# Scaling the first tile of gathered source rows on the vector engine, with the edge scale computed earlier in setup and the scaling semaphore split in two

A Trainium2 kernel in raw Bass, reviewed for correctness before it was run.

## The reference

~~~python
import numpy as np
import jax
import jax.numpy as jnp
def _softmax(x, axis=-1):
    return jax.nn.softmax(x, axis=axis)
def _gelu(x):
    return jax.nn.gelu(x, approximate=True)
def _silu(x):
    return jax.nn.silu(x)
def _sigmoid(x):
    return jax.nn.sigmoid(x)
def _layernorm(x, axis=-1, eps=1e-05):
    m = jnp.mean(x, axis=axis, keepdims=True)
    v = jnp.var(x, axis=axis, keepdims=True)
    return (x - m) / jnp.sqrt(v + eps)
def _scatter_add(tgt, idx, src, axis=0):
    return tgt.at[idx].add(src)
def _segment_sum(src, seg, n):
    return jax.ops.segment_sum(src, seg, n)
kernel_name = 'mk_gnn_resnorm_d2_gnn_r64_18499d'
def setup_inputs(seed: int=0):
    np.random.seed(seed)
    _w = jnp.asarray
    def _rec_inputs():
        import jax
        import jax.numpy as jnp
        _gk = jax.random.key(seed)
        x = -0.000202 + 1 * jax.random.normal(jax.random.fold_in(_gk, 1), (50000, 128), jnp.float32)
        src = jax.random.randint(jax.random.fold_in(_gk, 2), (12500,), 0, 50000, jnp.int32)
        dst = jnp.minimum((50000 * jax.random.uniform(jax.random.fold_in(_gk, 3), (12500,)) ** 2.0).astype(jnp.int32), 49999)
        _o = jnp.argsort(dst, stable=True)
        src = src[_o]
        dst = dst[_o]
        edge_type_16 = jax.random.randint(jax.random.fold_in(_gk, 12), (12500,), 0, 16, jnp.int32)
        edge_weight = jax.random.uniform(jax.random.fold_in(_gk, 13), (12500,), jnp.float32, 0.0, 0.999998)
        return (x, src, dst, edge_type_16, edge_weight)
    x, src, dst, edge_type_16, edge_weight = _rec_inputs()
    def _L0_gnn_setup():
        import jax, jax.numpy as jnp
        import numpy as np
        N = 50000
        E = 9375
        C_IN = 128
        C_OUT = 128
        LN_EPS = 1e-05
        def layer_norm(h, gamma, beta):
            mu = jnp.mean(h, axis=-1, keepdims=True)
            var = jnp.var(h, axis=-1, keepdims=True)
            return (h - mu) * jax.lax.rsqrt(var + LN_EPS) * gamma + beta
        key = jax.random.key(seed)
        ks = jax.random.split(key, 8)
        x = jax.random.normal(ks[0], (N, C_IN), dtype=jnp.float32)
        edge_index = jax.random.randint(ks[1], (2, E), 0, N, dtype=jnp.int64)
        edge_weight = jax.random.uniform(ks[2], (E,), dtype=jnp.float32)
        lim1 = 1.0 / np.sqrt(C_IN)
        pool_w = jax.random.uniform(ks[3], (C_IN, C_IN), minval=-lim1, maxval=lim1, dtype=jnp.float32)
        pool_b = jax.random.uniform(ks[4], (C_IN,), minval=-lim1, maxval=lim1, dtype=jnp.float32)
        lim2 = 1.0 / np.sqrt(2 * C_IN)
        final_w = jax.random.uniform(ks[5], (2 * C_IN, C_OUT), minval=-lim2, maxval=lim2, dtype=jnp.float32)
        final_b = jax.random.uniform(ks[6], (C_OUT,), minval=-lim2, maxval=lim2, dtype=jnp.float32)
        return {'x': x, 'edge_index': edge_index, 'edge_weight': edge_weight, 'pool_w': pool_w, 'pool_b': pool_b, 'ln_pool_g': jnp.ones((C_IN,), jnp.float32), 'ln_pool_b': jnp.zeros((C_IN,), jnp.float32), 'final_w': final_w, 'final_b': final_b, 'ln_final_g': jnp.ones((C_OUT,), jnp.float32), 'ln_final_b': jnp.zeros((C_OUT,), jnp.float32), 'coeff_raw': jnp.float32(0.5)}
    _L0_gnn_all = _L0_gnn_setup()
    _L0_gnn_in = {k: v for k, v in _L0_gnn_all.items() if k in ('pool_w', 'pool_b', 'ln_pool_g', 'ln_pool_b', 'final_w', 'final_b', 'ln_final_g', 'ln_final_b', 'coeff_raw')}
    del _L0_gnn_all
    def _L1_gnn_setup():
        import jax, jax.numpy as jnp
        import numpy as np
        N = 100000
        E = 25000
        IN_CH = 128
        OUT_CH = 128
        NUM_REL = 16
        NUM_BASES = 8
        key = jax.random.key(seed)
        k1, k2, k3, k4, k5, k6 = jax.random.split(key, 6)
        x = jax.random.normal(k1, (N, IN_CH), dtype=jnp.float32)
        edge_index = jax.random.randint(k2, (2, E), 0, N, dtype=jnp.int64)
        edge_type = jax.random.randint(k3, (E,), 0, NUM_REL, dtype=jnp.int64)
        wscale = np.sqrt(6.0 / (IN_CH + OUT_CH)).astype(np.float32)
        weight = jax.random.uniform(k4, (NUM_BASES + 1, IN_CH, OUT_CH), dtype=jnp.float32, minval=-wscale, maxval=wscale)
        cscale = np.sqrt(6.0 / (NUM_REL + NUM_BASES)).astype(np.float32)
        comp = jax.random.uniform(k5, (NUM_REL, NUM_BASES), dtype=jnp.float32, minval=-cscale, maxval=cscale)
        bias = jnp.zeros((OUT_CH,), dtype=jnp.float32)
        return {'x': x, 'weight': weight, 'comp': comp, 'bias': bias, 'edge_index': edge_index, 'edge_type': edge_type, 'num_nodes': N}
    _L1_gnn_all = _L1_gnn_setup()
    _L1_gnn_in = {k: v for k, v in _L1_gnn_all.items() if k in ('weight', 'comp', 'bias')}
    del _L1_gnn_all
    return {'x': x, 'src': src, 'dst': dst, 'edge_type_16': edge_type_16, 'edge_weight': edge_weight, 'L0_gnn_pool_w': _L0_gnn_in['pool_w'], 'L0_gnn_pool_b': _L0_gnn_in['pool_b'], 'L0_gnn_ln_pool_g': _L0_gnn_in['ln_pool_g'], 'L0_gnn_ln_pool_b': _L0_gnn_in['ln_pool_b'], 'L0_gnn_final_w': _L0_gnn_in['final_w'], 'L0_gnn_final_b': _L0_gnn_in['final_b'], 'L0_gnn_ln_final_g': _L0_gnn_in['ln_final_g'], 'L0_gnn_ln_final_b': _L0_gnn_in['ln_final_b'], 'L0_gnn_coeff_raw': _L0_gnn_in['coeff_raw'], 'L1_gnn_weight': _L1_gnn_in['weight'], 'L1_gnn_comp': _L1_gnn_in['comp'], 'L1_gnn_bias': _L1_gnn_in['bias']}
def reference(x, src, dst, edge_type_16, edge_weight, L0_gnn_pool_w, L0_gnn_pool_b, L0_gnn_ln_pool_g, L0_gnn_ln_pool_b, L0_gnn_final_w, L0_gnn_final_b, L0_gnn_ln_final_g, L0_gnn_ln_final_b, L0_gnn_coeff_raw, L1_gnn_weight, L1_gnn_comp, L1_gnn_bias):
    import jax
    import jax.numpy as jnp
    def _L0_gnn_ref(x, edge_index, edge_weight, pool_w, pool_b, ln_pool_g, ln_pool_b, final_w, final_b, ln_final_g, ln_final_b, coeff_raw):
        import jax, jax.numpy as jnp
        import numpy as np
        N = 50000
        E = 9375
        C_IN = 128
        C_OUT = 128
        LN_EPS = 1e-05
        def layer_norm(h, gamma, beta):
            mu = jnp.mean(h, axis=-1, keepdims=True)
            var = jnp.var(h, axis=-1, keepdims=True)
            return (h - mu) * jax.lax.rsqrt(var + LN_EPS) * gamma + beta
        src, dst = (edge_index[0], edge_index[1])
        coeff = jax.nn.softplus(coeff_raw)
        edge_features = x[src] * (1.0 + coeff * edge_weight[:, None])
        pooled = edge_features @ pool_w + pool_b
        pooled = jax.nn.relu(layer_norm(pooled, ln_pool_g, ln_pool_b))
        aggregate = jax.ops.segment_max(pooled, dst, num_segments=x.shape[0])
        aggregate = jnp.maximum(aggregate, 0.0)
        h = jnp.concatenate([x, aggregate], axis=-1)
        h = h @ final_w + final_b
        return jax.nn.relu(layer_norm(h, ln_final_g, ln_final_b))
    def _L1_gnn_ref(x, weight, comp, bias, edge_index, edge_type, num_nodes):
        import jax, jax.numpy as jnp
        import numpy as np
        N = 100000
        E = 25000
        IN_CH = 128
        OUT_CH = 128
        NUM_REL = 16
        NUM_BASES = 8
        src = edge_index[0]
        dst = edge_index[1]
        num_bases = comp.shape[1]
        coeff = comp[edge_type]
        msg = x[src]
        aggs = [jax.ops.segment_sum(msg * coeff[:, b:b + 1], dst, num_segments=num_nodes) for b in range(num_bases)]
        agg = jnp.stack(aggs, axis=1)
        deg = jax.ops.segment_sum(jnp.ones((src.shape[0],), dtype=x.dtype), dst, num_segments=num_nodes)
        agg = agg / jnp.maximum(deg, 1.0)[:, None, None]
        feat = jnp.concatenate([agg.reshape(num_nodes, -1), x], axis=1)
        out = feat @ weight.reshape(-1, weight.shape[-1]) + bias
        return out
    edge_index = jnp.stack([src, dst])
    x = _layernorm(x + _L0_gnn_ref(x, edge_index, edge_weight, L0_gnn_pool_w, L0_gnn_pool_b, L0_gnn_ln_pool_g, L0_gnn_ln_pool_b, L0_gnn_final_w, L0_gnn_final_b, L0_gnn_ln_final_g, L0_gnn_ln_final_b, L0_gnn_coeff_raw), axis=-1)
    x = _layernorm(x + _L1_gnn_ref(x, L1_gnn_weight, L1_gnn_comp, L1_gnn_bias, edge_index, edge_type_16, 50000), axis=-1)
    return x
_drawn_inputs = setup_inputs
def setup_inputs(seed=0):
    import zlib
    import numpy as np
    out = dict(_drawn_inputs(seed))
    spreads = {'L0_gnn_ln_pool_g': (1.0, 0.2),
     'L0_gnn_ln_pool_b': (0.0, 0.62),
     'L0_gnn_ln_final_g': (1.0, 0.2),
     'L0_gnn_ln_final_b': (0.0, 0.1),
     'L1_gnn_bias': (0.0, 0.1)}
    factors = {'edge_weight': 8.0, 'L0_gnn_pool_b': 5.554}
    for name, (base, spread) in spreads.items():
        noise = np.random.default_rng([zlib.crc32(name.encode()), seed]).standard_normal(out[name].shape)
        drawn = base * np.exp(spread * noise) if base else spread * noise
        out[name] = jnp.asarray(drawn.astype(out[name].dtype))
    for name, factor in factors.items():
        out[name] = (out[name] * factor).astype(out[name].dtype)
    return out
~~~

## The kernel before

This version passed the check below.

Parts that the change does not touch are left out, as marked.

~~~python
from contextlib import ExitStack
import concourse.bass as bass
from concourse import mybir
P = 128
CH = 4
SRC = CH
NB = 8
REL = 16
PARTS = 3
LN_EPS = 1e-5
SKIP = 1 << 20
SLOTS = 4
UNROLL = 2 * SLOTS
TYPE_TILES = 2 * SLOTS
PAIR = 2
ALU = mybir.AluOpType
ACT = mybir.ActivationFunctionType
F32 = mybir.dt.float32
BF16 = mybir.dt.bfloat16
I32 = mybir.dt.int32
U32 = mybir.dt.uint32
U8 = mybir.dt.uint8
AX_X = mybir.AxisListType.X
# ... lines 24 to 27 left out
class Chain:
# ... lines 29 to 36 left out
    def link(self, ins):
        self.need(self.mark(ins))
def run_steps(eng, plan, step, chain=None, marks=()):
    marks = list(marks)
    for first, last, unrolled in plan:
# ... lines 42 to 56 left out
def gnn_kernel(nc, x, src_cols, dst_cols, dst_next_cols, dst_rows, dst_prev_rows, type_line,
               weight_cols, pool_w, pool_b, ln_pool_g, ln_pool_b, final_w, final_b, ln_final_g, ln_final_b,
               coeff_raw, weight, comp, bias, out):
    N, D = x.shape
    TILES = src_cols.shape[1]
    EP = TILES * P
    ROWS = CH * P
    DENSE = -(-N // ROWS)
    TAIL = (N - (DENSE - 1) * ROWS) // CH
    EDGE = -(-TILES // CH)
    GROUPS = DENSE + EDGE
    LAST_TILES = TILES - (EDGE - 1) * CH
    PAIRS = TILES // PAIR
    assert DENSE == TILES and D == P and (N - (DENSE - 1) * ROWS) % CH == 0 and TILES % PAIR == 0
    LAST_A = GROUPS + 6
    LOOP_A = 3 * SLOTS
    LOOP_A_END = LOOP_A + (DENSE - 2 - LOOP_A) // UNROLL * UNROLL
    LOOP_E = -(-(DENSE + 7) // SLOTS) * SLOTS
    LOOP_E_END = LOOP_E + (GROUPS - 1 - LOOP_E) // SLOTS * SLOTS
    PLAN_A = [(0, LOOP_A - 1, 0), (LOOP_A, LOOP_A_END - 1, UNROLL), (LOOP_A_END, LOOP_E - 1, 0),
              (LOOP_E, LOOP_E_END - 1, SLOTS), (LOOP_E_END, LAST_A, 0)]
    LAST_C = PAIRS + 3
    LOOP_C = 2 * SLOTS
    LOOP_C_END = LOOP_C + (PAIRS - 2 - LOOP_C) // UNROLL * UNROLL
    PLAN_C = [(0, LOOP_C - 1, 0), (LOOP_C, LOOP_C_END - 1, UNROLL), (LOOP_C_END, LAST_C, 0)]
    x1_table = nc.dram_tensor("x1_table", [N, D], F32).ap()
    mask_line = nc.dram_tensor("mask_line", [1, TILES * P], U8).ap()
    x_dst_table = nc.dram_tensor("x_dst_table", [P, TILES * D], F32).ap()
    with ExitStack() as ctx:
        def sb(name, shape, dt=F32):
            return ctx.enter_context(nc.sbuf_tensor(name, shape, dt))
        def sem(name):
            return ctx.enter_context(nc.semaphore(name))
# ... lines 90 to 105 left out
        ones_sq = sb("ones_sq", [P, P])
        soft = sb("soft", [P, 7])
        src_i = sb("src_i", [P, TILES], I32)
        dst_i = sb("dst_i", [P, TILES], I32)
        dst_n = sb("dst_n", [P, TILES], I32)
        scat_i = sb("scat_i", [P, TILES], I32)
        same_next = sb("same_next", [P, TILES])
        e_scale = sb("e_scale", [P, TILES])
        e_weight = sb("e_weight", [P, TILES])
        inv_deg = sb("inv_deg", [P, TILES])
        same_prev = sb("same_prev", [P, EP], U8)
# ... lines 117 to 121 left out
        same_rows = sb("same_rows", [TILES, P], U8)
        rows = sb("rows", [P, SLOTS, CH + 1, D])
        x_dst = sb("x_dst", [P, SLOTS, D])
        xT = sb("xT", [P, 2, CH + 1, D])
# ... lines 126 to 137 left out
        x1 = work[:, 0:2 * CH, :].rearrange("p (b c) d -> p b c d", b=2)
        x1T = work[:, 2 * CH:4 * CH, :].rearrange("p (b c) d -> p b c d", b=2)
        hn = work[:, 4 * CH:8 * CH, :].rearrange("p (b c) d -> p b c d", b=4)
        agg_line = agg_all[:, :, :].rearrange("p t d -> p (t d)")
        types = y_root[0:PARTS * REL, 24 * D:24 * D + TYPE_TILES * P].bitcast(I32)
        def bias_rows(k, n):
            return y_root[0:PARTS, (12 + 2 * k) * D:(12 + 2 * k + n) * D].rearrange("p (v d) -> p v d", v=n)
        def bias_halves(k, n):
            return y_root[0:PARTS, (20 + k) * D:(20 + k) * D + n * D // 2].bitcast(BF16).rearrange("p (v d) -> p v d", v=n)
        seg = agg_now[0:TILES, :, :, :].rearrange("p b c d -> p (b c) d")
        prod = work[:, :, :].rearrange("p (b m t) d -> p b m t d", b=2, m=NB)
        sums = agg_now[:, 0, :, :].rearrange("p (b t) d -> p b t d", b=2)
        y_rows = agg_now[:, 1, :, :].rearrange("p (b t) d -> p b t d", b=2)
        ps = ctx.enter_context(nc.psum_tensor("ps", [P, 8, 512], F32))
        def banks(a, n):
            return ps[:, a:a + n, :].rearrange("p b n -> p (b n)")
        XT, H = banks(0, 2), [banks(2, 1), banks(3, 1)]
        VT, HE, PT = banks(4, 1), ps[:, 5, 0:D], ps[:, 5, D:2 * D]
        Y = [banks(6, 1), banks(7, 1)]
        CB = [banks(0, 2), banks(2, 2)]
        GT, MT, ST = banks(4, 1), [banks(5, 1), banks(6, 1)], banks(7, 1)
        names = ("first_in", "pool_in", "rest_in", "coeff_in", "e_weight_in", "vectors_in", "bases_in", "rows_of_dst_in", "index_in", "edges_in", "mask_made", "mask_stored",
                 "masks_in", "types_in", "onehot", "comp_ready", "const_ready", "ident_ready", "scat_ready",
                 "setup_dve", "bases_dve", "soft_dve", "soft_act", "pe_a", "act_a", "pe_b", "pe_e", "act_h", "dve_q", "act_q", "dve_m",
                 "dve_t", "dve_te", "pool_b", "pool_p", "pool_e", "e_ready", "dve_v", "dve_x", "pe_c", "pe_cp", "act_c", "dve_scan", "pe_d",
                 "act_y", "act_o", "dve_own", "deg_dve", "deg_pe", "root_centred", "col_sums", "root_ready", "c_own", "pe_g", "act_g",
                 "pe_cb", "dve_prod", "pe_m", "dve_y", "dve_sum", "pe_s", "dve_r", "act_r", "act_out")
        S = {n: sem(n) for n in names}
        def sems(name, n):
            return [sem(f"{name}{j}") for j in range(n)]
        rows_in, dst_in, src_in = sems("rows_in", SLOTS), sems("dst_in", SLOTS), sems("src_in", SLOTS)
        dst_stored = sems("dst_stored", SLOTS)
        x1_stored, x1_scattered, out_stored = sems("x1_stored", 2), sems("x1_scattered", 2), sems("out_stored", 2)
        x1_in, out_scattered = sems("x1_in", SLOTS), sems("out_scattered", SLOTS)
        full = (DENSE - 1) * ROWS
        x_groups, x1_groups, out_groups = (
            t[0:full, :].rearrange("(g p c) d -> g p (c d)", p=P, c=CH) for t in (x, x1_table, out))
        x_tail, x1_tail, out_tail = (t[full:N, :].rearrange("(p c) d -> p (c d)", c=CH) for t in (x, x1_table, out))
        W_TOP, W_POOL, W_BOT, W_ROOT, W_BASE = 0, 1, 2, 3, 4
        GAM_F, BET_F, GAM_P, BET_P = 3, 4, 5, 6
        N_CONST = 7
        TYPE_PARTS = -(-TILES // TYPE_TILES)
        EDG, RES, TOP, ROOT = 0, 1, CH + 1, 2 * CH + 1
        def cols(a, b):
            return slice(a * D, b * D)
        def is_group(c, k):
            return 0 <= c - k < GROUPS
        def is_dense(c, k):
            return 0 <= c - k < DENSE
# ... lines 187 to 193 left out
        def _(sp):
            def load(i, c):
                g, slot = SLOTS * i + c, c % SLOTS
                flat = rows[:, slot, 0:CH, :].rearrange("p c d -> p (c d)")
                if c == DENSE - 1:
                    into, of = flat[0:TAIL], x_tail
                elif c < DENSE:
                    into, of = flat, x_groups[g]
                elif c == GROUPS - 1:
                    into, of = flat[:, 0:LAST_TILES * D], x_dst_table[:, (g - DENSE) * CH * D:TILES * D]
                else:
                    into, of = flat, x_dst_table[:, bass.ds((g - DENSE) * CH * D, CH * D)]
                sp.dma_start(into, of).then_inc(rows_in[slot], 16)
# ... lines 207 to 211 left out
            def step(i, c):
# ... lines 213 to 216 left out
                if c == 0:
# ... lines 218 to 220 left out
                    sp.wait_ge(S["mask_stored"], 16)
                    sp.dma_start(same_prev[:, :], mask_line.broadcast_to([P, EP])).then_inc(S["masks_in"], 16)
                if c == 1:
                    for w, ap in ((W_BOT, final_w[D:2 * D, :]), (W_ROOT, weight[NB])):
# ... lines 225 to 234 left out
                if is_group(c, -1) and c + 1 >= SLOTS:
                    sp.wait_ge(S["dve_v"], s - 2)
                    load(i, c + 1)
                if c % TYPE_TILES == 0 and is_tile(c, 0):
                    n = min(TYPE_TILES, TILES - c) if c + TYPE_TILES > LOOP_A_END else TYPE_TILES
                    need(sp, S["onehot"], s // SLOTS if isinstance(s, int) else i + c // SLOTS)
                    sp.dma_start(types[:, 0:n * P], type_line[:, bass.ds(s * P, n * P)]
                                 .broadcast_to([PARTS * REL, n * P])).then_inc(S["types_in"], 16)
                if is_dense(c, 7):
                    sp.wait_ge(S["act_o"], s - 6)
                    b_ = outb[:, b, :, :].rearrange("p c d -> p (c d)")
                    tail = c - 7 == DENSE - 1
                    sp.dma_start(out_tail if tail else out_groups[s - 7], b_[0:TAIL] if tail else b_) \
                        .then_inc(out_stored[b], 16)
                if is_dense(c, 4):
                    sp.wait_ge(S["dve_x"], s - 3)
                    b_ = x1[:, b, :, :].rearrange("p c d -> p (c d)")
                    tail = c - 4 == DENSE - 1
                    sp.dma_start(x1_tail if tail else x1_groups[s - 4], b_[0:TAIL] if tail else b_) \
                        .then_inc(x1_stored[b], 16)
            run_steps(sp, PLAN_A, step)
        @block.gpsimd
        def _(pool):
# ... lines 258 to 264 left out
                      allow_small_or_imprecise_dtypes=True).then_inc(S["const_ready"], 1)
            pool.memset(agg_all[:, TILES:EDGE * CH, :], 0.0).then_inc(S["const_ready"], 1)
            pool.memset(carry[:, :, :], 0.0).then_inc(S["const_ready"], 1)
            pool.wait_ge(S["const_ready"], N_CONST)
            pool.affine_select(out=ident[:, :], in_=zero[:, :], compare_op=ALU.not_equal, fill=1.0, base=0,
                               pattern=[[-1, P]], channel_multiplier=1).then_inc(S["ident_ready"], 1)
            pool.wait_ge(S["index_in"], 16 * 2)
            last_node = pool.to_reg(N - 1)
            def indirect(*args):
                return pool.indirect_dma_start(*args, bounds_check=last_node, oob_is_err=False)
            def by(columns, t):
                return bass.IndirectOffsetOnAxis(ap=columns[:, t:t + 1].bitcast(U32), axis=0)
            def gather(rows_of, table, columns, t):
                return pool.indirect_dma_start(rows_of, None, table, by(columns, t))
            def gather_src(t):
                slot = t % SLOTS
                gather(rows[:, slot, SRC, :], x[:, :], src_i, t).then_inc(src_in[slot], 16)
            def gather_dst(t):
                slot = t % SLOTS
                indirect(x_dst[:, slot, :], None, x[:, :], by(dst_i, t)).then_inc(dst_in[slot], 16)
            def scale_src(t):
                slot = t % SLOTS
                pool.wait_ge(src_in[slot], 16 * (t // SLOTS + 1))
                r = rows[:, slot, SRC, :]
                pool.tensor_tensor(r, r, e_scale[:, t:t + 1].broadcast_to([P, D]), ALU.mult).then_inc(S["pool_e"], 1)
            for t in range(2):
                gather_src(t)
                gather_dst(t)
            pool.wait_ge(S["e_ready"], 1)
            scale_src(0)
            def step(s):
                b = s % 2
                if is_tile(s, -2):
                    t = s + 2
                    need(pool, S["pe_a"], s - 1)
                    gather_src(t)
                    if t >= SLOTS:
                        pool.wait_ge(dst_stored[t % SLOTS], 16 * since(0, t, t % SLOTS, SLOTS))
                    gather_dst(t)
                if is_tile(s, -1):
                    scale_src(s + 1)
                if s == 2:
                    pool.wait_ge(S["vectors_in"], 16 * 4)
                if is_dense(s, 2):
                    pool.wait_ge(S["dve_t"], s - 1)
                    h = hn[:, (s - 2) % SLOTS, :, :]
                    pool.tensor_tensor(h, h, vec_raw[:, BET_F:BET_F + 1, :].broadcast_to([P, CH, D]),
                                       ALU.add).then_inc(S["pool_b"], 1)
                if is_tile(s, 2):
                    pool.wait_ge(S["dve_te"], s - 1)
                    q = pooled[:, b, :]
                    pool.tensor_tensor(q, q, vec_raw[:, BET_P, :], ALU.add).then_inc(S["pool_p"], 1)
                if is_group(s, 4) and not is_dense(s, 4):
                    d = s - 4 - DENSE
                    n = LAST_TILES if s - 4 == GROUPS - 1 else CH
                    if d == 0:
                        pool.wait_ge(S["scat_ready"], 1)
                        for j in range(2):
                            pool.wait_ge(x1_stored[j], 16 * (DENSE // 2))
                    pool.wait_ge(S["dve_x"], s - 3)
                    for m in range(n):
                        indirect(x1_table[:, :], by(scat_i, d * CH + m), x1[:, b, m, :], None) \
                            .then_inc(x1_scattered[b], 16)
            for s in range(LAST_A + 1):
# ... lines 329 to 335 left out
            def gather_x1(q):
                slot = q % SLOTS
                for n in range(PAIR):
                    gather(rows[:, slot, n, :], x1_table[:, :], src_i, q * PAIR + n) \
                        .then_inc(x1_in[slot], 16)
            for q in range(2):
                gather_x1(q)
            def step_c(s):
# ... lines 344 to 346 left out
                if 0 <= s - 4 < PAIRS:
                    pool.wait_ge(S["act_out"], s - 3)
                    for n in range(PAIR):
                        indirect(out[:, :], by(scat_i, (s - 4) * PAIR + n),
                                 outb[:, s % 2, PAIR * (s // 2 % 2) + n, :], None) \
                            .then_inc(out_scattered[s % SLOTS], 16)
            for s in range(LAST_C + 1):
# ... lines 354 to 357 left out
        def _(pe):
            pe.wait_ge(S["ident_ready"], 1)
            pe.wait_ge(S["const_ready"], N_CONST)
            def step(i, c):
# ... lines 362 to 367 left out
                if is_group(c, 1):
                    need(pe, S["dve_t"], s - 2)
                    pe.matmul(H[1 - b], ones3[:, :], bias3[:, :], start=True, stop=False, skip_group_check=True)
                    for m in range(CH):
# ... lines 372 to 379 left out
                if is_group(c, 5):
                    pe.wait_ge(S["dve_x"], s - 4)
                    need(pe, S["act_c"], s - 5)
                    for m in range(CH):
                        last = pe.transpose(VT[:, cols(m, m + 1)], x1[:, 1 - b, m, :], ident[:, :])
                    last.then_inc(S["pe_c"], 1)
                if is_group(c, 6):
                    pe.wait_ge(S["act_c"], s - 5)
                    need(pe, S["act_o"], s - 7)
                    for m in range(CH):
                        last = pe.matmul(Y[b][:, cols(m, m + 1)], x1T[:, b, m, :], w_cen[:, W_ROOT, :],
                                         start=True, stop=True, skip_group_check=True)
                    last.then_inc(S["pe_d"], 1)
                if is_tile(c, 2):
                    pe.wait_ge(S["dve_te"], s - 1)
                if is_tile(c, 3):
                    pe.wait_ge(S["pool_p"], s - 2)
                    need(pe, S["dve_scan"], s - 3)
                    pe.transpose(PT, pooled[:, 1 - b, :], ident[:, :]).then_inc(S["pe_cp"], 1)
                if is_tile(c, 1):
                    pe.matmul(HE, ones3[:, :], pool_bias3[:, :], start=True, stop=False, skip_group_check=True)
                    pe.matmul(HE, xT[:, 1 - b, SRC, :], w_cen[:, W_POOL, :],
                              start=False, stop=True, skip_group_check=True).then_inc(S["pe_e"], 1)
                if is_group(c, 0):
                    need(pe, S["act_a"], s)
                    pe.wait_ge(rows_in[slot], 16 * since(i, c + SLOTS, slot, SLOTS))
                    if is_tile(c, 0):
                        pe.wait_ge(S["pool_e"], s + 1)
                    for m in range(CH + 1 if is_tile(c, 0) else CH):
                        last = pe.transpose(XT[:, cols(m, m + 1)], rows[:, slot, m, :], ident[:, :])
                    last.then_inc(S["pe_a"], 1)
                if c in beside:
                    beside[c]()
            def ends():
                pe.wait_ge(S["deg_dve"], 1)
                pe.matmul(GT[0:1, 0:TILES], seg[:, 1, P - 1:P], ident[0:TILES, 0:TILES], start=True, stop=True)
                pe.matmul(GT[0:1, P:P + TILES], seg[:, 2, P - 1:P], ident[0:TILES, 0:TILES], start=True, stop=True) \
                    .then_inc(S["deg_pe"], 1)
            def carries():
                pe.wait_ge(S["deg_dve"], 2)
                pe.matmul(GT[0:TILES, 0:1], carry[0:1, 2, 0:TILES], one[0:1, 0:1], start=True, stop=True) \
                    .then_inc(S["deg_pe"], 1)
            def to_columns():
                pe.wait_ge(S["deg_dve"], 3)
                pe.transpose(GT[:, 0:TILES], seg[:, 4, :], ident[0:TILES, 0:TILES]).then_inc(S["deg_pe"], 1)
            def root_column_sums():
                pe.wait_ge(S["deg_dve"], 4)
                pe.wait_ge(S["root_centred"], 1)
                pe.matmul(GT[:, 0:D], ones_sq[:, :], w_cen[:, W_ROOT, :], start=True, stop=True) \
                    .then_inc(S["col_sums"], 1)
            beside = {1: ends, 2: carries, 3: to_columns, 4: root_column_sums}
            run_steps(pe, PLAN_A, step)
            pe.wait_ge(S["act_o"], GROUPS)
            pe.wait_ge(S["dve_scan"], TILES)
            pe.wait_ge(S["dve_t"], GROUPS)
            pe.wait_ge(S["onehot"], 2 * TYPE_PARTS)
            pe.wait_ge(S["comp_ready"], 1)
            def step_c(i, c):
# ... lines 438 to 447 left out
                if c < PAIRS:
                    need(pe, S["act_g"], s)
                    pe.wait_ge(x1_in[slot], 16 * PAIR * since(i, c + SLOTS, slot, SLOTS))
                    for n in range(PAIR):
                        last = pe.transpose(GT[:, cols(n, n + 1)], rows[:, slot, n, :], ident[:, :])
                    last.then_inc(S["pe_g"], 1)
                def coefficients(n):
# ... lines 455 to 471 left out
        def _(act):
            vectors = (final_b, bias, pool_b, ln_final_g, ln_final_b, ln_pool_g, ln_pool_b)
            def vector_in(v, landed):
                act.dma_start(vec_raw[:, v, :], vectors[v].broadcast_to([P, D])).then_inc(landed, 16)
            act.dma_start(soft[:, 0:1], coeff_raw.broadcast_to([P, 1])).then_inc(S["coeff_in"], 16)
            vector_in(0, S["first_in"])
            vector_in(2, S["pool_in"])
            act.dma_start(e_weight[:, :], weight_cols).then_inc(S["e_weight_in"], 16)
            for v in (GAM_F, GAM_P, BET_P, BET_F):
                vector_in(v, S["vectors_in"])
            act.wait_ge(S["soft_dve"], 1)
            nc.scalar.activation(soft[:, 2:3], soft[:, 1:2], ACT.Exp, scale=-1.0).then_inc(S["soft_act"], 1)
            act.wait_ge(S["soft_act"], 1)
            nc.scalar.activation(soft[:, 3:4], soft[:, 2:3], ACT.Ln, bias=1.0).then_inc(S["soft_act"], 1)
            nc.scalar.activation(soft[:, 6:7], soft[:, 2:3], ACT.Sqrt)
            def later_loads():
# ... lines 488 to 491 left out
            def step(i, c):
                s = SLOTS * i + c
                b = c % 2
                if is_group(c, 1):
# ... lines 496 to 498 left out
                    if not is_dense(c, 1):
                        act.wait_ge(S["dve_scan"], TILES - 3 if c < DENSE + 3 else TILES)
                        nc.scalar.copy(agg_now[:, 1 - b, :, :], agg_all[:, bass.ds((s - 1 - DENSE) * CH, CH), :])
                    nc.scalar.copy(xT[:, 1 - b, 0:n, :].rearrange("p c d -> p (c d)"), XT[:, cols(0, n)]) \
# ... lines 503 to 505 left out
                if is_group(c, 6):
                    act.wait_ge(S["pe_c"], s - 5)
                    need(act, S["pe_d"], s - 7)
                    nc.scalar.activation(x1T[:, b, :, :].rearrange("p c d -> p (c d)"), VT, ACT.Identity,
                                         bias=one[:, 0:1]).then_inc(S["act_c"], 1)
                if 2 <= c <= GROUPS + 3:
                    act.wait_ge(S["dve_q"], s - 1)
# ... lines 513 to 523 left out
                elif is_group(c, 7):
                    act.wait_ge(S["pe_d"], s - 6)
                    nc.scalar.copy(y_root[:, bass.ds((s - 7 - DENSE) * CH * D, CH * D)], Y[1 - b]) \
                        .then_inc(S["act_o"], 1)
# ... lines 528 to 535 left out
                if is_dense(c, 6):
                    act.wait_ge(S["pe_d"], s - 5)
                    squared(Y[b], 1).then_inc(S["act_y"], 1)
            run_steps(act, PLAN_A, step)
# ... lines 540 to 560 left out
        def _(dve):
# ... lines 562 to 565 left out
            def centre(to, of, mean):
                n = to.shape[1]
                own.link(dve.tensor_reduce(mean, of, AX_X, ALU.add))
                own.link(dve.tensor_scalar(mean, mean, 1.0 / D, None, ALU.mult))
                own.mark(dve.tensor_tensor(to, of, mean.unsqueeze(2).broadcast_to([P, n, D]), ALU.subtract))
            dve.wait_ge(S["const_ready"], N_CONST)
            for k in (1, 2):
                own.mark(dve.tensor_scalar(part_mask[:, 0, k:k + 1], part_id[:, :], float(k), -1.0, ALU.is_ge, ALU.mult))
            def comp_masks():
                own.mark(dve.tensor_scalar(part_mask[:, 1, 0:1], part_id[:, :], float(REL), None, ALU.is_lt))
                own.mark(dve.tensor_scalar(part_mask[:, 1, 2:3], part_id[:, :], float(2 * REL), None, ALU.is_ge))
                own.link(dve.tensor_scalar(part_mask[:, 1, 1:2], part_id[:, :], float(REL), None, ALU.is_ge))
                own.link(dve.tensor_tensor(part_mask[:, 1, 1:2], part_mask[:, 1, 1:2], part_mask[:, 1, 2:3],
                                           ALU.subtract))
            def split3(value, parts, rem, masks, n):
                own.link(dve.tensor_copy(parts[0], value))
                own.link(dve.tensor_tensor(rem[0], value, parts[0], ALU.subtract))
                own.link(dve.tensor_copy(parts[1], rem[0]))
                own.link(dve.tensor_tensor(rem[1], rem[0], parts[1], ALU.subtract))
                own.link(dve.tensor_copy(parts[2], rem[1]))
                own.link(dve.tensor_scalar(rem[0], parts[0], masks[0:n, 0:1], None, ALU.mult))
                for k in range(1, PARTS):
                    own.link(dve.scalar_tensor_tensor(rem[0], parts[k], masks[0:n, k:k + 1], rem[0],
                                                      ALU.mult, ALU.add))
            def split_bias(n):
                whole, less, last = (bias_rows(k, n) for k in range(3))
                high, mid = (bias_halves(k, n) for k in range(2))
                own.link(dve.tensor_copy(high, whole))
                own.link(dve.scalar_tensor_tensor(less, high, part_mask[0:PARTS, 0, 1:2], whole, ALU.mult, ALU.add))
                own.link(dve.tensor_copy(mid, less))
                own.link(dve.scalar_tensor_tensor(last, mid, part_mask[0:PARTS, 0, 2:3], less, ALU.mult, ALU.add))
                return last
            dve.wait_ge(S["coeff_in"], 16)
            own.link(dve.tensor_scalar(soft[:, 4:5], soft[:, 0:1], -1.0, None, ALU.mult))
            dve.tensor_tensor(soft[:, 1:2], soft[:, 0:1], soft[:, 4:5], ALU.max).then_inc(S["soft_dve"], 1)
            dve.wait_ge(S["first_in"], 16 * 2)
            centre(vec_cen[:, 0:1, :], vec_raw[:, 0:1, :], row_mean[:, 12:13])
            centre(w_cen[:, 0:1, :], w_raw[:, 0:1, :], row_mean[:, 0:1])
            own.link(dve.tensor_copy(bias_rows(0, 1)[:, 0, :], vec_cen[0:PARTS, 0, :]))
            dve.tensor_copy(bias3[:, :].rearrange("p (c d) -> p c d", c=CH), split_bias(1).broadcast_to([PARTS, CH, D])) \
                .then_inc(S["setup_dve"], 1)
            dve.wait_ge(S["rows_of_dst_in"], 16 * 2)
            dve.tensor_tensor(same_rows[:, :], d_cur[:, :], d_prev[:, :], ALU.is_equal).then_inc(S["mask_made"], 1)
            dve.wait_ge(S["pool_in"], 16 * 2)
            centre(vec_cen[:, 2:3, :], vec_raw[:, 2:3, :], row_mean[:, 14:15])
            own.need(own.count)
            own.link(dve.tensor_copy(bias_rows(0, 1)[:, 0, :], vec_cen[0:PARTS, 2, :]))
            own.mark(dve.tensor_copy(pool_bias3[:, :], split_bias(1)[:, 0, :]))
            own.link(dve.tensor_reduce(row_mean[:, 1:2], w_raw[:, 1:2, :], AX_X, ALU.add))
            own.link(dve.tensor_scalar(row_mean[:, 1:2], row_mean[:, 1:2], 1.0 / D, None, ALU.mult))
            dve.tensor_tensor(w_cen[:, 1:2, :], w_raw[:, 1:2, :], row_mean[:, 1:2].unsqueeze(2).broadcast_to([P, 1, D]),
                              ALU.subtract).then_inc(S["setup_dve"], 1)
            dve.wait_ge(S["soft_act"], 2)
            dve.wait_ge(S["e_weight_in"], 16)
            own.link(dve.tensor_scalar(soft[:, 5:6], soft[:, 0:1], 0.0, soft[:, 3:4], ALU.max, ALU.add))
            dve.tensor_scalar(e_scale[:, :], e_weight[:, :], soft[:, 5:6], 1.0, ALU.mult, ALU.add) \
                .then_inc(S["e_ready"], 1)
            same, pos, run, deg = (seg[:, k, :] for k in (0, 1, 2, 3))
            def runs_in_rows():
                own.link(dve.tensor_tensor(same, d_cur[:, :], d_prev[:, :], ALU.is_equal))
                own.mark(dve.tensor_tensor_scan(run, same, same, 1.0, ALU.mult, ALU.min))
                own.link(dve.tensor_copy(deg, same))
                own.link(dve.memset(deg[:, 0:1], 0.0))
                dve.tensor_tensor_scan(pos, deg, deg, 0.0, ALU.mult, ALU.add).then_inc(S["deg_dve"], 1)
            def bottom_and_root():
                dve.wait_ge(S["rest_in"], 16 * 3)
                own.link(dve.tensor_tensor(w_raw[:, W_ROOT, :], w_raw[:, W_ROOT, :], ident[:, :], ALU.add))
                centre(vec_cen[:, 1:2, :], vec_raw[:, 1:2, :], row_mean[:, 13:14])
                own.link(dve.tensor_reduce(row_mean[:, W_BOT:W_ROOT + 1], w_raw[:, W_BOT:W_ROOT + 1, :], AX_X, ALU.add))
                own.link(dve.tensor_scalar(row_mean[:, W_BOT:W_ROOT + 1], row_mean[:, W_BOT:W_ROOT + 1], 1.0 / D, None,
                                           ALU.mult))
                dve.tensor_tensor(w_cen[:, W_BOT:W_ROOT + 1, :], w_raw[:, W_BOT:W_ROOT + 1, :],
                                  row_mean[:, W_BOT:W_ROOT + 1].unsqueeze(2).broadcast_to([P, 2, D]),
                                  ALU.subtract).then_inc(S["root_centred"], 1)
            def root_with_bias():
                dve.wait_ge(S["col_sums"], 1)
                root = w_cen[:, W_ROOT, :]
                own.link(dve.scalar_tensor_tensor(root, GT[:, 0:D], -1.0 / D, root, ALU.mult, ALU.add))
                dve.scalar_tensor_tensor(root, vec_cen[:, 1, :], 1.0 / D, root, ALU.mult, ALU.add) \
                    .then_inc(S["root_ready"], 1)
            def degrees_and_root():
# ... lines 647 to 649 left out
            def tile_ends():
                dve.wait_ge(S["deg_pe"], 1)
                own.mark(dve.tensor_scalar(carry[:, 0, 0:TILES], GT[0:1, 0:TILES], 1.0, None, ALU.add))
                own.link(dve.tensor_copy(carry[:, 1, 0:TILES], GT[0:1, P:P + TILES]))
                dve.tensor_tensor_scan(carry[:, 2, 1:TILES], carry[:, 1, 0:TILES - 1], carry[:, 0, 0:TILES - 1], 0.0,
                                       ALU.mult, ALU.add).then_inc(S["deg_dve"], 1)
            def inverse_degrees():
                dve.wait_ge(S["deg_pe"], 2)
                own.link(dve.tensor_copy(carry_col[:, :], GT[0:TILES, 0:1]))
                own.link(dve.scalar_tensor_tensor(pos, run, carry_col[:, 0:1], pos, ALU.mult, ALU.add))
                own.link(dve.tensor_scalar(deg, pos, 1.0, None, ALU.add))
                dve.reciprocal(seg[:, 4, :], deg).then_inc(S["deg_dve"], 1)
            def degree_columns():
# ... lines 663 to 667 left out
                dve.scalar_tensor_tensor(scat_i[:, :], same_next[:, :], float(SKIP), dst_i[:, :],
                                         ALU.mult, ALU.add).then_inc(S["scat_ready"], 1)
            def columns_and_ids():
                degree_columns()
# ... lines 672 to 675 left out
            def basis_coefficients():
                split3(comp_raw[:, :], [comp_split[:, k, :] for k in range(PARTS)],
                       [comp_rest[:, k, :] for k in range(2)], part_mask[:, 1, :], K3)
                dve.tensor_copy(comp_rep[:, :, :], comp_rest[:, 0, :].unsqueeze(2).broadcast_to([K3, NB, P])) \
                    .then_inc(S["comp_ready"], 1)
            def relation_ids():
                comp_masks()
                own.link(dve.tensor_scalar(rel_id[:, :], part_mask[0:K3, 1, 1:2], -float(REL), part_id[0:K3, :],
                                           ALU.mult, ALU.add))
                own.link(dve.scalar_tensor_tensor(rel_id[:, :], part_mask[0:K3, 1, 2:3], -float(2 * REL),
                                                  rel_id[:, :], ALU.mult, ALU.add))
            def one_hot(i, c):
                s = SLOTS * i + c
                n = min(TYPE_TILES, TILES - c) if c + TYPE_TILES > LOOP_A_END else TYPE_TILES
                dve.wait_ge(S["types_in"], 8 * i + 16 * (c // TYPE_TILES + 1))
                dve.tensor_scalar(onehot[:, bass.ds(s * P, n * P)], types[:, 0:n * P], rel_id[:, 0:1], None,
# ... lines 692 to 706 left out
            def step(i, c):
# ... lines 708 to 712 left out
                if is_tile(c, 4):
                    if c == 4:
                        dve.wait_ge(S["masks_in"], 16)
                    dve.wait_ge(S["pe_cp"], s - 3)
                    need(dve, S["dve_scan"], s - 4)
                    first = 0.0 if c == 4 else agg_line[:, bass.ds((s - 4) * P - 1, 1)]
                    dve.tensor_tensor_scan(agg_line[:, bass.ds((s - 4) * P, P)], same_prev[:, bass.ds((s - 4) * P, P)],
                                           PT, first, ALU.mult, ALU.max).then_inc(S["dve_scan"], 1)
                if 2 <= c <= GROUPS + 3:
                    own.need(own.count)
# ... lines 723 to 738 left out
                if is_group(c, 3):
                    if is_dense(c, 3):
                        dve.wait_ge(S["pool_b"], s - 2)
                    h = hn[:, (c - 3) % SLOTS, :, :].rearrange("p c d -> p (c d)")
                    dve.scalar_tensor_tensor(h, h, 0.0, rows[:, (c - 3) % SLOTS, 0:CH, :].rearrange("p c d -> p (c d)"),
                                             ALU.max, ALU.add).then_inc(S["dve_v"], 1)
                    own.need(read_at)
                    dve.wait_ge(S["dve_v"], s - 2)
                    for m in range(CH):
                        own.mark(dve.bn_stats(bn[:, RES + m, :], hn[:, (c - 3) % SLOTS, m, :]))
                if 2 <= c <= GROUPS + 3:
                    dve.wait_ge(S["act_q"], s - 1)
                if is_tile(c, 2):
                    need(dve, S["pe_cp"], s - 3)
                    dve.scalar_tensor_tensor(pooled[:, b, :], HE, st[:, 7, EDG:EDG + 1],
                                             vec_raw[:, GAM_P, :], ALU.mult, ALU.mult).then_inc(S["dve_te"], 1)
                if is_group(c, 4):
                    dve.scalar_tensor_tensor(st[:, 3, TOP:TOP + CH], st[:, 3, RES:TOP], -0.5, st[:, 7, RES:TOP],
                                             ALU.mult, ALU.mult).then_inc(S["dve_m"], 1)
                if is_group(c, 2):
                    for m in range(CH):
# ... lines 760 to 762 left out
                        if m < CH - 1:
                            own.mark(last)
                    last.then_inc(S["dve_t"], 1)
                    if not is_dense(c, 2):
                        h = hn[:, (c - 2) % SLOTS, :, :]
                        dve.wait_ge(S["dve_t"], s - 1)
                        own.mark(dve.tensor_tensor(
                            h, h, vec_raw[:, BET_F:BET_F + 1, :].broadcast_to([P, CH, D]), ALU.add))
                if is_group(c, 4):
# ... lines 772 to 777 left out
                    for m in range(CH):
# ... lines 779 to 781 left out
                        if m < CH - 1:
                            own.mark(last)
                    last.then_inc(S["dve_x"], 1)
                if c % TYPE_TILES == SLOTS and is_tile(c, SLOTS):
                    one_hot(i, c - SLOTS)
# ... lines 787 to 838 left out
def kernel(x, src, dst, edge_type_16, edge_weight, L0_gnn_pool_w, L0_gnn_pool_b, L0_gnn_ln_pool_g,
# ... lines 840 to 845 left out
    N, E = x.shape[0], src.shape[0]
# ... lines 847 to 868 left out
    for name, a in arrays.items():
# ... lines 870 to 872 left out
        aps[name] = nc.dram_tensor(f"in_{name}", a.shape, mybir.dt.from_np(a.dtype), kind="ExternalInput").ap()
    aps["out"] = nc.dram_tensor("out_rows", x.shape, F32, kind="ExternalOutput").ap()
# ... lines 875 to 878 left out
~~~

## The change

The first edge tile's source rows are now scaled on the vector engine, directly after it has computed `e_scale`, instead of on GpSimd. The `e_scale` computation moves ahead of the mask and the pool-weight setup, so the first transposes on the tensor engine can start sooner. GpSimd scales tiles 1 and up and counts them in `scaled`. The tensor engine waits on `first_scaled` for tile 0 and on `scaled` for every later tile.

~~~diff
--- before.py
+++ after.py
@@ -158,9 +158,9 @@
         GT, MT, ST = banks(4, 1), [banks(5, 1), banks(6, 1)], banks(7, 1)
         names = ("first_in", "pool_in", "rest_in", "coeff_in", "e_weight_in", "vectors_in", "bases_in", "rows_of_dst_in", "index_in", "edges_in", "mask_made", "mask_stored",
                  "masks_in", "types_in", "onehot", "comp_ready", "const_ready", "ident_ready", "scat_ready",
                  "setup_dve", "bases_dve", "soft_dve", "soft_act", "pe_a", "act_a", "pe_b", "pe_e", "act_h", "dve_q", "act_q", "dve_m",
-                 "dve_t", "dve_te", "pool_b", "pool_p", "pool_e", "e_ready", "dve_v", "dve_x", "pe_c", "pe_cp", "act_c", "dve_scan", "pe_d",
+                 "dve_t", "dve_te", "pool_b", "pool_p", "scaled", "first_scaled", "e_ready", "dve_v", "dve_x", "pe_c", "pe_cp", "act_c", "dve_scan", "pe_d",
                  "act_y", "act_o", "dve_own", "deg_dve", "deg_pe", "root_centred", "col_sums", "root_ready", "c_own", "pe_g", "act_g",
                  "pe_cb", "dve_prod", "pe_m", "dve_y", "dve_sum", "pe_s", "dve_r", "act_r", "act_out")
         S = {n: sem(n) for n in names}
         def sems(name, n):
@@ -285,14 +285,13 @@
             def scale_src(t):
                 slot = t % SLOTS
                 pool.wait_ge(src_in[slot], 16 * (t // SLOTS + 1))
                 r = rows[:, slot, SRC, :]
-                pool.tensor_tensor(r, r, e_scale[:, t:t + 1].broadcast_to([P, D]), ALU.mult).then_inc(S["pool_e"], 1)
+                pool.tensor_tensor(r, r, e_scale[:, t:t + 1].broadcast_to([P, D]), ALU.mult).then_inc(S["scaled"], 1)
             for t in range(2):
                 gather_src(t)
                 gather_dst(t)
             pool.wait_ge(S["e_ready"], 1)
-            scale_src(0)
             def step(s):
                 b = s % 2
                 if is_tile(s, -2):
                     t = s + 2
@@ -403,9 +402,9 @@
                 if is_group(c, 0):
                     need(pe, S["act_a"], s)
                     pe.wait_ge(rows_in[slot], 16 * since(i, c + SLOTS, slot, SLOTS))
                     if is_tile(c, 0):
-                        pe.wait_ge(S["pool_e"], s + 1)
+                        pe.wait_ge(*((S["first_scaled"], 1) if c == 0 else (S["scaled"], s)))
                     for m in range(CH + 1 if is_tile(c, 0) else CH):
                         last = pe.transpose(XT[:, cols(m, m + 1)], rows[:, slot, m, :], ident[:, :])
                     last.then_inc(S["pe_a"], 1)
                 if c in beside:
@@ -603,8 +602,17 @@
             centre(w_cen[:, 0:1, :], w_raw[:, 0:1, :], row_mean[:, 0:1])
             own.link(dve.tensor_copy(bias_rows(0, 1)[:, 0, :], vec_cen[0:PARTS, 0, :]))
             dve.tensor_copy(bias3[:, :].rearrange("p (c d) -> p c d", c=CH), split_bias(1).broadcast_to([PARTS, CH, D])) \
                 .then_inc(S["setup_dve"], 1)
+            dve.wait_ge(S["soft_act"], 2)
+            dve.wait_ge(S["e_weight_in"], 16)
+            own.link(dve.tensor_scalar(soft[:, 5:6], soft[:, 0:1], 0.0, soft[:, 3:4], ALU.max, ALU.add))
+            dve.tensor_scalar(e_scale[:, :], e_weight[:, :], soft[:, 5:6], 1.0, ALU.mult, ALU.add) \
+                .then_inc(S["e_ready"], 1)
+            dve.wait_ge(S["e_ready"], 1)
+            dve.wait_ge(src_in[0], 16)
+            dve.tensor_scalar(rows[:, 0, SRC, :], rows[:, 0, SRC, :], e_scale[:, 0:1], None, ALU.mult) \
+                .then_inc(S["first_scaled"], 1)
             dve.wait_ge(S["rows_of_dst_in"], 16 * 2)
             dve.tensor_tensor(same_rows[:, :], d_cur[:, :], d_prev[:, :], ALU.is_equal).then_inc(S["mask_made"], 1)
             dve.wait_ge(S["pool_in"], 16 * 2)
             centre(vec_cen[:, 2:3, :], vec_raw[:, 2:3, :], row_mean[:, 14:15])
@@ -614,13 +622,8 @@
             own.link(dve.tensor_reduce(row_mean[:, 1:2], w_raw[:, 1:2, :], AX_X, ALU.add))
             own.link(dve.tensor_scalar(row_mean[:, 1:2], row_mean[:, 1:2], 1.0 / D, None, ALU.mult))
             dve.tensor_tensor(w_cen[:, 1:2, :], w_raw[:, 1:2, :], row_mean[:, 1:2].unsqueeze(2).broadcast_to([P, 1, D]),
                               ALU.subtract).then_inc(S["setup_dve"], 1)
-            dve.wait_ge(S["soft_act"], 2)
-            dve.wait_ge(S["e_weight_in"], 16)
-            own.link(dve.tensor_scalar(soft[:, 5:6], soft[:, 0:1], 0.0, soft[:, 3:4], ALU.max, ALU.add))
-            dve.tensor_scalar(e_scale[:, :], e_weight[:, :], soft[:, 5:6], 1.0, ALU.mult, ALU.add) \
-                .then_inc(S["e_ready"], 1)
             same, pos, run, deg = (seg[:, k, :] for k in (0, 1, 2, 3))
             def runs_in_rows():
                 own.link(dve.tensor_tensor(same, d_cur[:, :], d_prev[:, :], ALU.is_equal))
                 own.mark(dve.tensor_tensor_scan(run, same, same, 1.0, ALU.mult, ALU.min))
~~~

## The check

The check is the build for the chip, then a run in the instruction-level simulator with its race detector on. The run must end, and the outputs must be finite and agree with the reference within bounds. The ways it can end:

A. it passes
B. a data race: two accesses to the same memory (SBUF, PSUM or DRAM) that nothing orders, a PSUM bank conflict among them
C. a semaphore race: a wait that different increments can meet, or an increment or clear that is not ordered with a wait and can change what the wait sees
D. deadlock or hang: instructions wait on each other for ever, whether the build finds the cycle, the simulator stops, or the run times out
E. NaN or inf turns up in an output or on the way
F. wrong values: finite, but they differ from the reference by more than the check allows
G. a read of memory that was never written or still holds another tile's data, or an access out of bounds
H. the build refuses the kernel: no space, an operand or instruction that the hardware rules do not allow, or a check of the builder such as low-precision accumulation
I. the chip stops the program with an error

## The review, before the run

**Counts of `scaled`.** GpSimd no longer calls `scale_src(0)`. Its step 0 calls `scale_src(1)` through `is_tile(s, -1)`, so tile t raises `scaled` to t. The tensor engine waits for `(S["scaled"], s)` at step s ≥ 1, which is tile s exactly. The value 0 is never waited for, because c == 0 takes `first_scaled`. Loops start at c = `LOOP_A` = 12, so c == 0 occurs once, outside any loop. Only one engine increments each semaphore. Safe.

**`rows[:, 0, SRC, :]`, first use.**
- Gather 0 writes it, and the vector engine waits `src_in[0]` ≥ 16 before scaling in place.
- The transpose waits `first_scaled` ≥ 1.
- Gather 4 refills the slot in GpSimd step 2, behind `need(pool, S["pe_a"], s - 1)`, which is `pe_a` ≥ 1.
- The chain is gather 0, scaling, transpose, gather 4, so GpSimd needs no wait of its own for gather 0.
- The group loads write only planes `0:CH` of the slot.

**`src_in[0]`.** The vector engine waits for 16 and GpSimd's first wait is for 32, at tile 4. The second increment cannot come before `pe_a` reaches 1, which follows the vector engine's wait. No other increment can satisfy it.

**`e_scale` and `soft`.** `own.link` orders `soft[:, 5:6]` before `e_scale`. `dve.wait_ge(S["e_ready"], 1)` then covers the read of `e_scale[:, 0:1]` as a scalar on the same engine. This matters because program order alone does not make such a read safe (the Trainium skill, "VectorE: DVE Perf Modes"). `soft_act` ≥ 2 still guards `soft[:, 3:4]`, and `e_weight_in` guards the weights.

**Deadlock.**
- The vector engine now waits for `soft_act` before making the mask. ACT reaches Exp and Ln after `soft_dve` alone, and that increment precedes the new wait.
- It also waits for gather 0, which GpSimd issues before its own wait for `e_ready`. The gather needs `const_ready` and `index_in`.
- The sync engine blocks at c == 0 on `mask_stored`, and the mask now follows gather 0. A cycle would need the index loads to sit behind that block. The loads are in lines left out. Tile 0 needs them from the start, so they most likely belong to the opening loads.

**Ordering lost by moving `e_ready` earlier.** Formerly `pool_e` ≥ 1 implied that the vector engine had passed the whole setup, `w_cen[:, W_POOL, :]` and `pool_bias3` included. Now it does not. The HE matmuls in step 1 read both and show no wait beside them. They need an explicit `setup_dve` ≥ 2 earlier in the tensor engine's step. That wait is in a part left out. The two `setup_dve` increments would serve little purpose without it. This place deserves the least trust.

**Other consumers.** Mask storage follows `mask_made`. GpSimd's later additions wait for `vectors_in`, `dve_t` and `dve_te`. The tensor engine itself waits for `ident_ready` and `const_ready`. The vector engine only gains waits, and its order of writes to `bias_rows`, `bias3` and `pool_bias3` is unchanged. The bias scratch ends below column 22 D of `y_root` and the types start at 24 D, so an earlier start of the other engines brings no overlap.

**Operands and names.** The new `tensor_scalar` uses an fp32 `[P, 1]` scalar and identical input and output patterns, all on 128 partitions from partition 0. An exactly in-place operation is sound even in a two-port mode. Both visible uses of `pool_e` are replaced. There is one more semaphore, about 95 named ones in all.

**Numerics.** It is the same fp32 product, with a per-partition scalar in place of a broadcast tensor. No new uninitialised read appears.

Chances: A 0.87, B 0.05, C 0.01, D 0.04, E 0.005, F 0.01, G 0.005, H 0.008, I 0.002.

Forecast: A

## The result

The version passed the check. It also gave the right result on a Trainium2 chip.

## An earlier try

An earlier version of this change failed with a semaphore race:

~~~text
SemaphoreRace: PE (I-2324) waits for semaphore $135 scaled >= 1, which can be met by DVE (I-6342) (incremented it to 1) and also by Pool (I-544) (incremented it to 2): on hardware the wait may pass after either.
~~~

From that version to this one:

~~~diff
--- before.py
+++ after.py
@@ -153,19 +153,19 @@
             return ps[:, a:a + n, :].rearrange("p b n -> p (b n)")
         XT, H = banks(0, 2), [banks(2, 1), banks(3, 1)]
         VT, HE, PT = banks(4, 1), ps[:, 5, 0:D], ps[:, 5, D:2 * D]
         Y = [banks(6, 1), banks(7, 1)]
         CB = [banks(0, 2), banks(2, 2)]
         GT, MT, ST = banks(4, 1), [banks(5, 1), banks(6, 1)], banks(7, 1)
         names = ("first_in", "pool_in", "rest_in", "coeff_in", "e_weight_in", "vectors_in", "bases_in", "rows_of_dst_in", "index_in", "edges_in", "mask_made", "mask_stored",
                  "masks_in", "types_in", "onehot", "comp_ready", "const_ready", "ident_ready", "scat_ready",
                  "setup_dve", "bases_dve", "soft_dve", "soft_act", "pe_a", "act_a", "pe_b", "pe_e", "act_h", "dve_q", "act_q", "dve_m",
-                 "dve_t", "dve_te", "pool_b", "pool_p", "scaled", "e_ready", "dve_v", "dve_x", "pe_c", "pe_cp", "act_c", "dve_scan", "pe_d",
+                 "dve_t", "dve_te", "pool_b", "pool_p", "scaled", "first_scaled", "e_ready", "dve_v", "dve_x", "pe_c", "pe_cp", "act_c", "dve_scan", "pe_d",
                  "act_y", "act_o", "dve_own", "deg_dve", "deg_pe", "root_centred", "col_sums", "root_ready", "c_own", "pe_g", "act_g",
                  "pe_cb", "dve_prod", "pe_m", "dve_y", "dve_sum", "pe_s", "dve_r", "act_r", "act_out")
         S = {n: sem(n) for n in names}
         def sems(name, n):
             return [sem(f"{name}{j}") for j in range(n)]
         rows_in, dst_in, src_in = sems("rows_in", SLOTS), sems("dst_in", SLOTS), sems("src_in", SLOTS)
         dst_stored = sems("dst_stored", SLOTS)
         x1_stored, x1_scattered, out_stored = sems("x1_stored", 2), sems("x1_scattered", 2), sems("out_stored", 2)
         x1_in, out_scattered = sems("x1_in", SLOTS), sems("out_scattered", SLOTS)
@@ -397,19 +397,19 @@
                     pe.transpose(PT, pooled[:, 1 - b, :], ident[:, :]).then_inc(S["pe_cp"], 1)
                 if is_tile(c, 1):
                     pe.matmul(HE, ones3[:, :], pool_bias3[:, :], start=True, stop=False, skip_group_check=True)
                     pe.matmul(HE, xT[:, 1 - b, SRC, :], w_cen[:, W_POOL, :],
                               start=False, stop=True, skip_group_check=True).then_inc(S["pe_e"], 1)
                 if is_group(c, 0):
                     need(pe, S["act_a"], s)
                     pe.wait_ge(rows_in[slot], 16 * since(i, c + SLOTS, slot, SLOTS))
                     if is_tile(c, 0):
-                        pe.wait_ge(S["scaled"], s + 1)
+                        pe.wait_ge(*((S["first_scaled"], 1) if c == 0 else (S["scaled"], s)))
                     for m in range(CH + 1 if is_tile(c, 0) else CH):
                         last = pe.transpose(XT[:, cols(m, m + 1)], rows[:, slot, m, :], ident[:, :])
                     last.then_inc(S["pe_a"], 1)
                 if c in beside:
                     beside[c]()
             def ends():
                 pe.wait_ge(S["deg_dve"], 1)
                 pe.matmul(GT[0:1, 0:TILES], seg[:, 1, P - 1:P], ident[0:TILES, 0:TILES], start=True, stop=True)
                 pe.matmul(GT[0:1, P:P + TILES], seg[:, 2, P - 1:P], ident[0:TILES, 0:TILES], start=True, stop=True) \
@@ -605,19 +605,19 @@
                 .then_inc(S["setup_dve"], 1)
             dve.wait_ge(S["soft_act"], 2)
             dve.wait_ge(S["e_weight_in"], 16)
             own.link(dve.tensor_scalar(soft[:, 5:6], soft[:, 0:1], 0.0, soft[:, 3:4], ALU.max, ALU.add))
             dve.tensor_scalar(e_scale[:, :], e_weight[:, :], soft[:, 5:6], 1.0, ALU.mult, ALU.add) \
                 .then_inc(S["e_ready"], 1)
             dve.wait_ge(S["e_ready"], 1)
             dve.wait_ge(src_in[0], 16)
             dve.tensor_scalar(rows[:, 0, SRC, :], rows[:, 0, SRC, :], e_scale[:, 0:1], None, ALU.mult) \
-                .then_inc(S["scaled"], 1)
+                .then_inc(S["first_scaled"], 1)
             dve.wait_ge(S["rows_of_dst_in"], 16 * 2)
             dve.tensor_tensor(same_rows[:, :], d_cur[:, :], d_prev[:, :], ALU.is_equal).then_inc(S["mask_made"], 1)
             dve.wait_ge(S["pool_in"], 16 * 2)
             centre(vec_cen[:, 2:3, :], vec_raw[:, 2:3, :], row_mean[:, 14:15])
             own.need(own.count)
             own.link(dve.tensor_copy(bias_rows(0, 1)[:, 0, :], vec_cen[0:PARTS, 2, :]))
             own.mark(dve.tensor_copy(pool_bias3[:, :], split_bias(1)[:, 0, :]))
             own.link(dve.tensor_reduce(row_mean[:, 1:2], w_raw[:, 1:2, :], AX_X, ALU.add))
             own.link(dve.tensor_scalar(row_mean[:, 1:2], row_mean[:, 1:2], 1.0 / D, None, ALU.mult))
~~~

## Which parts matter

Each of these was run through the same check:

- the change without its part at lines 607 to 607 (from `dve.wait_ge(S["rows_of_dst_in"], 16 * 2)`) of the kernel before: deadlocked ("DeadlockException: Deadlock detected! / simulate(): machine quiescent with 20 timeline(s) still parked — deadlock: /   core 0 I-2324: parked on DeviceAcquire { device: Engine { engine: PE, component: WAIT_STAGE }, role: OTHER, parts: DeviceParts { mask: 65535, mode: 0 } }")
- the change without its part at lines 618 to 622 (from `dve.wait_ge(S["soft_act"], 2)`) of the kernel before: failed with a data race ("RaceCondition: Single-core race (core 0) / WRITE(e_scale) without proper synchronization with prior op READ(e_scale) which is Pool instruction #22, but this WRITE is only synchronized with Pool instructions through #14. / Prior Instruction I-544 :  PL TensorTensor wait:S[src_in1]>=16 out=[dt.float32@rows_set+1152:[[2560, 128], [1, 128]]] in=[dt.float32@rows_set+1152:[[2560, 128], [1, 128]], dt.float32@e_scale_set+1:[[98, 128], [0, 128]]] op=AluOpType.mult  update:S[scaled]++1")

## Why

**One engine per semaphore.** GpSimd alone raises `scaled`. Its step 0 calls `scale_src(1)`, so tile t raises it to t. The vector engine alone raises `first_scaled`, once. The tensor engine's wait, `pe.wait_ge(*((S["first_scaled"], 1) if c == 0 else (S["scaled"], s)))`, therefore has only one increment that can be the first to meet each value.

The earlier try decides this point. There both engines raised `scaled` and the tensor engine waited for `s + 1`. The value 1 arises only at s = 0, the transpose of tile 0. The checker reported that `DVE (I-6342)` or `Pool (I-544)` could meet that wait.

The operands printed for I-544 in the data-race run show `e_scale_set+1` and `rows_set+1152`. With 5 × 128 = 640 elements per slot and 4 × 128 = 512 to plane `SRC`, 1152 is slot 1, plane 4, which is tile 1. Nothing orders GpSimd's scaling of tile 1 against the vector engine's scaling of tile 0. Had GpSimd come first, tile 0 could have been transposed unscaled.

**The count after the split.** The wait had to drop from `s + 1` to `s`. If `s + 1` had stayed, the last tile would have waited for `TILES` while GpSimd raises only `TILES - 1` (not run).

**`e_scale` written once, early.** The vector engine's write raises `e_ready`, which releases GpSimd. The run that kept the old block at lines 618 to 622 failed with `WRITE(e_scale) without proper synchronization with prior op READ(e_scale)`. The second write came after GpSimd had been let go, and nothing held it until GpSimd's reads were done. Deleting the old block is therefore part of what makes the move sound.

**The early block must exist.** The run without it deadlocked.
- On GpSimd, `pool.wait_ge(S["e_ready"], 1)` stands after the four opening gathers and before step 0.
- On the tensor engine, the wait for `first_scaled` stands in step 0 before that step's transposes and before `pe_a` is raised.
- With the block absent and the old lines deleted, no code raises either semaphore. Both engines wait for increments that do not exist; this is not a cycle.

The tool names PE I-2324 among 20 parked timelines. That is the same number the earlier try gave for the wait at tile 0, although the deadlock message prints no semaphore.

**Tile 0's rows.** `dve.wait_ge(src_in[0], 16)` orders the scaling after gather 0. Gather 4 refills the slot in GpSimd's step 2, behind `need(pool, S["pe_a"], s - 1)`, which is `pe_a` ≥ 1. That comes after the transposes, and those come after `first_scaled`. Without the wait on `src_in[0]`, the scaling could run on rows still being gathered (not run).

**The scalar on the same engine.** `dve.wait_ge(S["e_ready"], 1)` stands between the write of `e_scale` and its use as `e_scale[:, 0:1]`. The Trainium skill, "VectorE: DVE Perf Modes", reports that a per-partition scalar just written by the same engine is read stale without such a wait. A run without this wait is not shown.

**Not settled.** The HE matmuls read `pool_bias3` and `w_cen[:, W_POOL, :]`, and an early `e_ready` no longer implies that these are written. The race detector passed them, so something orders them. The printed lines do not show which wait does it, nor where the index loads stand relative to the sync engine's wait for `mask_stored`.

## On a chip

The printed runs do not show whether the simulator would catch a missing wait at a same-engine read-after-write, such as `e_scale[:, 0:1]` right after its producer. The skill page on the Vector engine reports stale reads there without a semaphore, and the code has `dve.wait_ge(S["e_ready"], 1)` between the two. The chip run shown gave the right result, but it does not try other timings.

## The review in hindsight

The forecast was right. The deciding step was the count: "tile t raises `scaled` to t", no wait for 0, and "Only one engine increments each semaphore." That is exactly the property the earlier try lacked, and its semaphore race confirms that this was the place to count. The chain "gather 0, scaling, transpose, gather 4" also holds as written.

The review gave its least trust to the HE matmuls, whose ordering through `e_ready` had been lost. That worry was well founded as reasoning: the move did remove an implied order. The pass shows that another wait covers it, in lines that are left out.

One thing went unsaid. The review treated the moved `e_scale` block as a pure move and did not note that the deletion of the old copy is itself needed for safety. The run that kept the copy raced with GpSimd's read.

## What to carry to other kernels

When one item of a counted stream moves to another engine, give it its own semaphore and recount the waits of the rest. If two unordered engines raise one counter, a wait can be met by the wrong one. When a producer is moved earlier, make sure the old copy is gone: a second write after the consumer has been released is a data race unless it is ordered after the consumer's reads. Check also that the moved block still raises every semaphore that others wait for, since leaving it out parks them for ever.
